# A change to a kernel

A Trainium2 kernel in Tile for eight cores. Each change is traced through the code before it is run; then its result is given, and at the end why.

## The inputs

From the reference program:

~~~python
kernel_name = 'mk_prb_d2_jaxref_r8_7000af'
~~~

The reference program's inputs, by name, type and shape, before any split over the cores:

~~~text
L0_attn_x: bfloat16 [16, 256, 128]
L0_attn_A_log: bfloat16 [128, 16]
L0_attn_D_param: bfloat16 [128]
L0_attn_W_bc: bfloat16 [128, 32]
L0_attn_W_dt: bfloat16 [128, 64]
L0_attn_W_dtproj: bfloat16 [64, 128]
L0_attn_b_dtproj: bfloat16 [128]
L0_ffn_gate_w: bfloat16 [8, 128]
L0_ffn_w1: bfloat16 [8, 128, 512]
L0_ffn_b1: bfloat16 [8, 512]
L0_ffn_w2: bfloat16 [8, 512, 128]
L0_ffn_b2: bfloat16 [8, 128]
L1_attn_W_Q: bfloat16 [128, 128]
L1_attn_W_K: bfloat16 [128, 128]
L1_attn_W_V: bfloat16 [128, 128]
L1_ffn_gamma: bfloat16 [128]
L1_ffn_beta: bfloat16 [128]
L1_ffn_Wg: bfloat16 [8, 128]
L1_ffn_bg: bfloat16 [8]
L1_ffn_W1: bfloat16 [8, 512, 128]
L1_ffn_b1: bfloat16 [8, 512]
L1_ffn_W2: bfloat16 [8, 128, 512]
L1_ffn_b2: bfloat16 [8, 128]
~~~

## The kernel

This version passes the check below.

~~~python
import numpy as np
import ml_dtypes
import concourse.bass as bass
from concourse import mybir
from concourse.libnrt import PhysicalAddress
from concourse.replica_groups import get_dma_mask_from_physical, logical_to_physical_core_id
AF = mybir.ActivationFunctionType
OP = mybir.AluOpType
AX = mybir.AxisListType
F32 = mybir.dt.float32
BF = mybir.dt.bfloat16
E, FO, TT = 8, 4, 4
EPS = 1e-5
NPE = 2
def input_shard_spec():
    return {"L0_attn_x": (("core_a", "core_b", "hbm"), None, None)}
def _constants():
    ident = np.eye(128, dtype=np.float32)
    blocksum = np.zeros((128, 128), np.float32)
    for p in range(128):
        blocksum[p, p // 16 * 16:p // 16 * 16 + 16] = 1.0
    rsum = np.zeros((128, 8), np.float32)
    for p in range(128):
        rsum[p, p // 16] = 1.0
    idb = np.zeros((128, 16, 16), np.float32)
    for p in range(128):
        for j in range(16):
            if j % 8 == p // 16:
                idb[p, p % 16, j] = 1.0
    sel = np.zeros((128, NPE + 1, 128), np.float32)
    sel[:, NPE] = np.eye(128, dtype=np.float32) - 1.0 / 128.0
    for g in range(NPE):
        for m in range(128):
            sel[8 * g + m // 16, g, m] = 1.0
    a = np.concatenate([ident, blocksum, rsum, idb.reshape(128, 256)], axis=1).astype(ml_dtypes.bfloat16)
    return a, sel.reshape(128, (NPE + 1) * 128).astype(ml_dtypes.bfloat16)
def kernel(tc, ins, outs):
    nc = tc.nc
    PSUM = bass.MemoryType.PSUM
    S, SP = nc.scalar, nc.sync
    ET = mybir.EngineType
    x_in = ins["L0_attn_x"]
    out = outs[0]
    ca, cs = _constants()
    cst_d = nc.inline_tensor(ca, name="own_consts")
    sel_d = nc.inline_tensor(cs, name="own_sel")
    ncst = ca.shape[1]
    with (
        tc.tile_pool(name="sb", bufs=1) as sb,
        tc.tile_pool(name="wk", bufs=2) as wk,
        tc.tile_pool(name="pm", bufs=1, space=PSUM) as pm,
        tc.tile_pool(name="px", bufs=1, space=PSUM) as px,
        tc.tile_pool(name="pacc", bufs=1, space=PSUM) as pacc,
    ):
        def T(shape, dt=F32, name=None):
            return sb.tile(shape, dt, name=name)
        o_sb = T([128, TT * 128], BF, "o_sb")
        with tc.manual_schedule(engines={ET.PE, ET.Activation, ET.DVE, ET.Pool}):
            _layers(tc, ins, x_in, cst_d, sel_d, ncst, T, wk, pm, px, pacc, o_sb)
        every = T([128, 8, TT * 128], BF, "every")
        of = out[:, :, :].rearrange("b l d -> (b l) d").rearrange("(r p t) d -> p r (t d)", r=8, t=TT)
        with tc.collective(replica_groups=[list(range(8))], shared_outs=[every[:]], sems=7) as cc:
            for arm in tc.SwitchCoreId([ET.Pool, ET.SP, ET.Activation], n=128):
                base = arm.logical - arm.logical % 8
                rank = arm.logical % 8
                root = logical_to_physical_core_id(base, arm.node_id_4)
                groups = ((1,), (2,), (4,), (5,), (3,), (6,), (7,))
                if rank:
                    recv = cc.sems[[rank in g for g in groups].index(True)]
                    pa = PhysicalAddress.from_phys(root, node_id=arm.node_id_4)
                    cc.remote_dma(every[:, rank], o_sb[:], remote_sem=recv, pid=pa.pnc, routing_id=pa.rid,
                                  dma_engine_mask=get_dma_mask_from_physical(int(arm) % 128, root))
                else:
                    cc.wait_entry_barrier(synchronizes=[every[:]])
                    SP.dma_start(out=of[:, 0], in_=o_sb[:])
                    for n, (g, recv) in enumerate(zip(groups, cc.sems)):
                        total = 0
                        for r in g:
                            src = logical_to_physical_core_id(base + r, arm.node_id_4)
                            total += bin(get_dma_mask_from_physical(src, root)).count("1")
                        own = every[:, g[0]:g[-1] + 1]
                        cc.wait_inc(recv, total, acquire=[own])
                        (S if n % 2 else SP).dma_start(out=of[:, g[0]:g[-1] + 1], in_=own)
def _layers(tc, ins, x_in, cst_d, sel_d, ncst, T, wk, pm, px, pacc, o_sb):
    nc = tc.nc
    PSUM = bass.MemoryType.PSUM
    V, S, G, PE, SP = nc.vector, nc.scalar, nc.gpsimd, nc.tensor, nc.sync
    fl = lambda a: a.rearrange("p t d -> p (t d)")
    x_sb = T([128, TT, 128], BF, "x_sb")
    SP.dma_start(out=x_sb[:], in_=x_in[:, :, :].rearrange("b l d -> (b l) d").rearrange("(p t) d -> p t d", t=TT))
    cst = T([128, ncst], BF, "cst")
    S.dma_start(out=cst[:], in_=cst_d[:, :])
    wdt = T([128, 64], BF, "wdt")
    SP.dma_start(out=wdt[:], in_=ins["L0_attn_W_dt"][:, :])
    wdtp = T([64, 128], BF, "wdtp")
    S.dma_start(out=wdtp[:], in_=ins["L0_attn_W_dtproj"][:, :])
    alog = T([128, 16], BF, "alog")
    SP.dma_start(out=alog[:], in_=ins["L0_attn_A_log"][:, :])
    brow = T([1, 128], BF, "brow")
    SP.dma_start(out=brow[:], in_=ins["L0_attn_b_dtproj"][:].unsqueeze(0))
    wbc = T([128, 32], BF, "wbc")
    SP.dma_start(out=wbc[:], in_=ins["L0_attn_W_bc"][:, :])
    sel = T([128, (NPE + 1) * 128], BF, "sel")
    SP.dma_start(out=sel[:], in_=sel_d[:, :])
    rows = T([19, 128], BF, "rows")
    SP.dma_start(out=rows[0:8, :], in_=ins["L0_ffn_gate_w"][:, :])
    SP.dma_start(out=rows[8:16, :], in_=ins["L1_ffn_Wg"][:, :])
    SP.dma_start(out=rows[16:17, :], in_=ins["L0_attn_D_param"][:].unsqueeze(0))
    SP.dma_start(out=rows[17:18, :], in_=ins["L1_ffn_gamma"][:].unsqueeze(0))
    SP.dma_start(out=rows[18:19, :], in_=ins["L1_ffn_beta"][:].unsqueeze(0))
    b1r = T([16, 512], BF, "b1r")
    SP.dma_start(out=b1r[0:8, :], in_=ins["L0_ffn_b1"][:, :])
    SP.dma_start(out=b1r[8:16, :], in_=ins["L1_ffn_b1"][:, :])
    b2a = T([128, 128], BF, "b2a")
    b2b = T([128, 128], BF, "b2b")
    wbp = T([128, TT, 128], BF, "wbp")
    for z in (b2a, b2b, wbp):
        G.memset(z[:], 0.0)
    SP.dma_start(out=b2a[0:8, :], in_=ins["L0_ffn_b2"][:, :])
    bgr = T([1, 8], BF, "bgr")
    SP.dma_start(out=bgr[:], in_=ins["L1_ffn_bg"][:].unsqueeze(0))
    cg = T([128, 2, 8], F32, "cg")
    w1a = [T([128, 2, 512], BF, f"w1a{i}") for i in range(4)]
    w2a = [T([128, 2, FO, 128], BF, f"w2a{i}") for i in range(4)]
    def load_w0(i):
        SP.dma_start(out=w1a[i][:], in_=ins["L0_ffn_w1"][2 * i:2 * i + 2].rearrange("e p f -> p e f"))
        SP.dma_start(out=w2a[i][:], in_=ins["L0_ffn_w2"][2 * i:2 * i + 2].rearrange("e (p o) d -> p e o d", o=FO))
    load_w0(0)
    ident = cst[:, 0:128]
    blocksum = cst[:, 128:256]
    rsum = cst[:, 256:264]
    idb = cst[:, 264:520].rearrange("p (h j) -> p h j", j=16)
    S.preload_act_table_set("natural_log_exp_and_others")
    ones = T([128, 128], BF, "ones")
    eps = T([128, 2], F32, "eps")
    V.memset(eps[:, 0:1], EPS)
    V.memset(eps[:, 1:2], EPS * EPS)
    V.memset(ones[:], 1.0)
    abar = T([128, 16, 2, 256], F32, "abar")
    V.memset(abar[:].rearrange("p g b l -> p (g b) l")[:, :, 0:1], 0.0)
    st = T([128, TT, 6], F32, "st")
    mv = T([128, TT, 2], F32, "mv")
    for t in range(TT):
        V.bn_stats(st[:, t, :], x_sb[:, t, :])
    for t in range(TT):
        V.bn_aggr(mv[:, t, :], st[:, t, :])
    lnv = T([128, TT], F32, "lnv")
    rstd = T([128, TT], F32, "rstd")
    nmr = T([128, TT], F32, "nmr")
    pad = pacc.tile([128, 128], F32, name="pad", tag="acc")
    def fill(n):
        for _ in range(n):
            PE.matmul(pad[:], lhsT=ones[:], rhs=ones[:], start=True, stop=True)
    fill(22)
    with (
        tc.tile_pool(name="pA", bufs=2, space=PSUM) as pA,
        tc.tile_pool(name="pA1", bufs=1, space=PSUM) as pA1,
    ):
        wdtT_ps = pA1.tile([64, 128], BF, name="wdtT_ps", tag="x")
        PE.transpose(wdtT_ps[:], wdt[:], ident)
        wdtT = T([64, 128], BF, "wdtT")
        S.copy(wdtT[:], wdtT_ps[:])
        S.activation(lnv[:], mv[:, :, 1], AF.Ln, bias=eps[:, 0:1])
        S.activation(rstd[:], lnv[:], AF.Exp, scale=-0.5)
        V.scalar_tensor_tensor(nmr[:], mv[:, :, 0], -1.0, rstd[:], OP.mult, OP.mult)
        xh = T([128, TT, 128], BF, "xh")
        for t in range(TT):
            if t < 3:
                V.tensor_scalar(xh[:, t, :], x_sb[:, t, :], mv[:, t, 0:1], rstd[:, t:t + 1], OP.subtract, OP.mult)
            else:
                S.activation(xh[:, t, :], x_sb[:, t, :], AF.Identity, bias=nmr[:, t:t + 1], scale=rstd[:, t:t + 1])
        xrT_ps = px.tile([128, TT, 128], BF, name="xrT_ps", tag="acx")
        for t in range(TT):
            PE.transpose(xrT_ps[:, t, :], x_sb[:, t, :], ident)
        wc_ps = pA1.tile([128, 128], F32, name="wc_ps", tag="x")
        PE.matmul(wc_ps[:], lhsT=wdtT[:], rhs=wdtp[:], start=True, stop=True)
        wc = T([128, 128], BF, "wc")
        S.copy(wc[:], wc_ps[:])
        expA = T([128, 16], F32, "expA")
        S.activation(expA[:], alog[:], AF.Exp)
        xrT = T([128, TT, 128], BF, "xrT")
        V.tensor_copy(xrT[:], xrT_ps[:])
        xhT_ps = pm.tile([128, TT, 128], BF, name="xhT_ps", tag="m")
        fill(8)
        for t in range(TT):
            PE.transpose(xhT_ps[:, t, :], xh[:, t, :], ident)
        bdt_ps = pA1.tile([128, 1], F32, name="bdt_ps", tag="x")
        PE.matmul(bdt_ps[:], lhsT=brow[:], rhs=ones[0:1, 0:1], start=True, stop=True)
        bdt = T([128, 1], F32, "bdt")
        V.tensor_copy(bdt[:], bdt_ps[:])
        xTn = T([128, 128, TT], BF, "xTn")
        for h in (slice(0, 64), slice(64, 128)):
            S.copy(xTn[:, h, :], xhT_ps[:].rearrange("d t p -> d p t")[:, h, :])
        xTnf = xTn[:].rearrange("d p t -> d (p t)")
        wbr = T([128, 2, 8, 16], BF, "wbr")
        selA = T([128, 128, 16], BF, "selA")
        def mk_selA(q):
            G.tensor_tensor(
                selA[:, 32 * q:32 * q + 32, :],
                ident[:, 32 * q:32 * q + 32].unsqueeze(2).to_broadcast([128, 32, 16]),
                expA[:].unsqueeze(1).to_broadcast([128, 32, 16]),
                OP.mult,
            )
        mk_selA(0)
        G.tensor_copy(wbr[:], wbc[:].rearrange("p (c n) -> p c n", c=2).unsqueeze(2).to_broadcast([128, 2, 8, 16]))
        for q in range(1, 4):
            mk_selA(q)
        selA2 = selA[:].rearrange("p d n -> p (d n)")
        z_ps = [pA.tile([128, 256], F32, name="z_ps", tag="a") for j in range(2)]
        zc = T([128, 512], F32, "zc")
        lz = T([128, 512], F32, "lz")
        delta = T([128, 512], BF, "delta")
        u = T([128, 512], BF, "u")
        hf = [slice(0, 256), slice(256, 512)]
        fill(6)
        rz = T([128, 512], F32, "rz")
        xT = T([128, TT, 128], BF, "xT")
        V.tensor_copy(xT[:], xhT_ps[:])
        for j in range(2):
            PE.matmul(z_ps[j][:], lhsT=wc[:], rhs=xTnf[:, hf[j]], start=True, stop=True)
        for j in range(2):
            S.activation(zc[:, hf[j]], z_ps[j][:], AF.Abs, bias=bdt[:])
            V.tensor_scalar(rz[:, hf[j]], z_ps[j][:], bdt[:], 0.0, OP.add, OP.max)
        fill(6)
        bc_ps = [px.tile([128, 512], F32, name="bc_ps0", tag="acx"), pm.tile([128, 512], F32, name="bc_ps1", tag="m")]
        for c in range(2):
            PE.matmul(bc_ps[c][:], lhsT=wbr[:, c].rearrange("p a n -> p (a n)"), rhs=xTnf, start=True, stop=True)
        fill(4)
        prep_ps = pacc.tile([128, 160], BF, name="prep_ps", tag="acc")
        rowsT_ps = prep_ps[:, 128:147]
        b1T_ps = prep_ps[:, 0:128].rearrange("p (a b) -> p a b", b=16)
        PE.transpose(rowsT_ps, rows[:], ident[:19, :19])
        for fo in range(FO):
            PE.transpose(b1T_ps[:, fo, :], b1r[:].rearrange("e (p o) -> e o p", o=FO)[:, fo, :], ident[:16, :16])
            PE.transpose(b1T_ps[:, FO + fo, :], b1r[:, fo * 128:(fo + 1) * 128], ident[:16, :16])
        for j in range(2):
            S.activation(zc[:, hf[j]], zc[:, hf[j]], AF.Exp, scale=-1.0)
        for j in range(2):
            S.activation(lz[:, hf[j]], zc[:, hf[j]], AF.Ln, bias=1.0)
        cols = T([128, 19], F32, "cols")
        b1T = T([128, 2 * FO, 16], F32, "b1T")
        wgT, dpar, gam, bet = cols[:, 8:16], cols[:, 16:17], cols[:, 17:18], cols[:, 18:19]
        bcr = T([128, 2, 512], BF, "bcr")
        S.copy(bcr[:, 0, :], bc_ps[0][:])
        for j in range(2):
            V.tensor_tensor(delta[:, hf[j]], rz[:, hf[j]], lz[:, hf[j]], OP.add)
        for j in range(2):
            V.tensor_tensor(u[:, hf[j]], delta[:, hf[j]], xTnf[:, hf[j]], OP.mult)
        V.tensor_copy(cols[:], rowsT_ps)
        V.tensor_copy(b1T[:], b1T_ps)
        gwT = T([128, 8], BF, "gwT")
        G.tensor_copy(gwT[:], cols[:, 0:8])
        diagD = T([128, 128], BF, "diagD")
        G.tensor_tensor(diagD[:], ident, dpar.to_broadcast([128, 128]), OP.mult)
        wgg = T([128, 8], F32, "wgg")
        wgh = T([128, 8], BF, "wgh")
        wgl = T([128, 8], BF, "wgl")
        wgb = T([128, 8], BF, "wgb")
        betr = T([128, 128], BF, "betr")
        G.tensor_tensor(wgg[:], wgT, gam.to_broadcast([128, 8]), OP.mult)
        G.tensor_copy(wgh[:], wgg[:])
        G.tensor_tensor(wgl[:], wgg[:], wgh[:], OP.subtract)
        G.tensor_copy(wgb[:], wgT)
        G.tensor_copy(betr[:], bet.to_broadcast([128, 128]))
        u_rep = T([128, 16, 512], BF, "u_rep")
        wqkv = T([128, 3, 128], BF, "wqkv")
        for g in (2, 6, 3, 8, 4, 9, 5, 10, 7, 11, 12, 13, 14, 15):
            SP.dma_start(out=u_rep[:, g, :], in_=u[8 * g:8 * g + 8, :].unsqueeze(1).to_broadcast([8, 16, 512]))
            if g == 10:
                load_w0(1)
            if g == 11:
                for j, n in enumerate(("W_Q", "W_K", "W_V")):
                    SP.dma_start(out=wqkv[:, j, :], in_=ins["L1_attn_" + n][:, :])
        load_w0(2)
        load_w0(3)
        xTf = fl(xT[:])
        b8 = lambda a: a[:].unsqueeze(2).to_broadcast([128, TT, 8])
        POOL_BX = {0: 6, 1: 8, 3: 9, 5: 10, 6: 11, 7: 12, 8: 13, 9: 14, 10: 15}
        bxs = [wk.tile([128, 512], BF, name="bx", tag="bx", bufs=16) for g in range(16)]
        def decay(k):
            s_ps = pA.tile([128, 2, 512], F32, name="s_ps", tag="a")
            for j in range(2):
                g = 2 * k + j
                PE.matmul(s_ps[:, j, :], lhsT=selA2[:, g * 128:(g + 1) * 128], rhs=delta[:], start=True, stop=True)
            S.activation(
                abar[:, 2 * k:2 * k + 2].rearrange("p g b l -> p (g b) l")[:, :, 1:256],
                s_ps[:].rearrange("p g (b l) -> p (g b) l", b=2)[:, :, 1:256],
                AF.Exp, scale=-1.0,
            )
        def decay1(g):
            s_ps = pA.tile([128, 512], F32, name="s_ps", tag="a")
            PE.matmul(s_ps[:], lhsT=selA2[:, g * 128:(g + 1) * 128], rhs=delta[:], start=True, stop=True)
            S.activation(abar[:, g, :, 1:256], s_ps[:].rearrange("p (b l) -> p b l", b=2)[:, :, 1:256], AF.Exp, scale=-1.0)
        def up_(g):
            up = pA1.tile([128, 512], F32, name="up", tag="x")
            PE.matmul(up[:], lhsT=sel[:, g * 128:(g + 1) * 128], rhs=u[:], start=True, stop=True)
            V.tensor_tensor(bxs[g][:], up[:], bcr[:, 0, :], OP.mult)
        def bx_(g, eng):
            eng.tensor_tensor(bxs[g][:], u_rep[:, g, :], bcr[:, 0, :], OP.mult)
        hss = {}
        def scan(g):
            hss[g] = wk.tile([128, 512], BF, name="hs", tag="hs", bufs=6)
            V.tensor_tensor_scan(hss[g][:], abar[:, g].rearrange("p b l -> p (b l)"), bxs[g][:], 0.0, OP.mult, OP.add)
            if g not in (13, 15):
                hx_(g, G)
            if g in POOL_BX:
                bx_(POOL_BX[g], G)
        def hx_(g, eng):
            eng.tensor_tensor(bxs[g][:], hss[g][:], bcr[:, 1, :], OP.mult)
        def ymm(g):
            for t in range(TT):
                PE.matmul(acc[t][:, 8 * g:8 * g + 8], lhsT=bxs[g][:].rearrange("q (p t) -> q t p", t=TT)[:, t, :], rhs=rsum,
                          start=False, stop=False, skip_group_check=True)
        S.copy(bcr[:, 1, :], bc_ps[1][:])
        def router_a(lg, name, gap=lambda: None):
            m8 = T([128, TT, 8], F32, name + "m8")
            for t in range(TT):
                V.max(m8[:, t, :], lg[:, t, :])
            gap()
            ex = T([128, TT, 8], F32, name + "ex")
            V.tensor_tensor(ex[:], lg[:], m8[:, :, 0:1].to_broadcast([128, TT, 8]), OP.subtract)
            mk = T([128, TT, 8], F32, name + "mk")
            V.tensor_tensor(mk[:], lg[:], m8[:, :, 1:2].to_broadcast([128, TT, 8]), OP.is_ge)
            return ex, mk
        def router_b(ex, mk, w_out, epsk, name, gap=lambda: None):
            zs = T([128, TT], F32, name + "zs")
            V.tensor_reduce(zs[:], ex[:], AX.X, OP.add)
            V.tensor_tensor(mk[:], mk[:], ex[:], OP.mult)
            gap()
            ss = T([128, TT], F32, name + "ss")
            V.tensor_reduce(ss[:], mk[:], AX.X, OP.add)
            V.scalar_tensor_tensor(ss[:], zs[:], epsk, ss[:], OP.mult, OP.add)
            V.reciprocal(ss[:], ss[:])
            V.tensor_tensor(w_out[:], mk[:], b8(ss), OP.mult)
            V.tensor_copy(wbp[:, :, 0:8], w_out[:])
            return wbp
        T_wT = {}
        def bias2(wb, b2, name, copy, first=False):
            wT_ps = pm.tile([128, 512], F32, name=name + "wT_ps", tag="m")
            for t in range(TT):
                PE.matmul(wT_ps[:, t * 128:(t + 1) * 128], lhsT=wb[:, t, :], rhs=ident, start=True, stop=True)
            yield
            wT = T_wT[name] = T([128, 512], BF, name + "wT")
            copy(wT[:], wT_ps[:])
            yield
            for t in range(TT):
                PE.matmul(acc[t], lhsT=wT[:, t * 128:(t + 1) * 128], rhs=b2[:], start=first and t % 2 == 0, stop=False, skip_group_check=True)
            yield
        decay1(0)
        up_(0)
        decay1(1)
        decay(1)
        scan(0)
        up_(1)
        bx_(2, V)
        scan(1)
        decay(2)
        lg_ps = pm.tile([128, TT + 1, 8], F32, name="lg_ps", tag="m")
        for t in range(TT):
            PE.matmul(lg_ps[:, t, :], lhsT=xrT[:, t, :], rhs=gwT[:], start=True, stop=True)
        PE.matmul(lg_ps[:, TT, :], lhsT=ones[:], rhs=gwT[:], start=True, stop=True)
        lg0 = T([128, TT, 8], F32, "lg0")
        gs0 = T([128, TT, 8], F32, "gs0")
        V.tensor_tensor(lg0[:], lg_ps[:, 0:TT, :], b8(rstd), OP.mult)
        bx_(3, V)
        V.tensor_tensor(gs0[:], lg_ps[:, TT:TT + 1, :].to_broadcast([128, TT, 8]), b8(nmr), OP.mult)
        scan(2)
        V.tensor_tensor(lg0[:], lg0[:], gs0[:], OP.add)
        bx_(4, V)
        decay(3)
        ex0, mk0 = router_a(lg0, "r0")
        scan(3)
        bx_(5, V)
        scan(4)
        decay(4)
        decay(5)
        decay(6)
        decay(7)
        S.activation(ex0[:], ex0[:], AF.Exp)
        S.preload_act_table_set("gelu_and_others")
        scan(5)
        w0 = T([128, TT, 8], F32, "w0")
        ach = [pacc.tile([128, 2, 128], F32, name="acc0", tag="acc"), px.tile([128, 2, 128], F32, name="acc1", tag="acx")]
        acc = [ach[t // 2][:, t % 2, :] for t in range(TT)]
        H2 = (slice(0, 2), slice(2, 4))
        def add_acc(src, start=False, halves=(0, 1)):
            for h in halves:
                PE.matmul(fl(ach[h][:]), lhsT=ident, rhs=fl(src[:, H2[h]]), start=start, stop=False, skip_group_check=True)
        add_acc(x_sb, start=True)
        for t in range(TT):
            PE.matmul(acc[t], lhsT=xT[:, t, :], rhs=diagD[:], start=False, stop=False, skip_group_check=True)
        st0 = {}
    with (
        tc.tile_pool(name="ph", bufs=3, space=PSUM, reuse_waits="tile") as ph,
        tc.tile_pool(name="po", bufs=2, space=PSUM, reuse_waits="tile") as po,
    ):
        def moe(w1_of, w2_of, xin, bias_of, nm, done, close, step, scaled=None):
            hT, oes, last = {}, {}, None
            def hidden(i):
                e, fo = divmod(i, FO)
                pool, tag = (po, "oe") if i == 3 else (ph, "h")
                h_ps = pool.tile([128, 512], F32, name=nm + "h_ps", tag=tag)
                PE.matmul(h_ps[:], lhsT=w1_of(e, fo), rhs=xin, start=True, stop=True)
                hT[i] = wk.tile([128, 512], BF, name=nm + "hT", tag="hT", bufs=6)
                return S.activation(hT[i][:], h_ps[:], AF.Gelu, bias=bias_of(e, fo))
            for i in range(E * FO + 2):
                if i < E * FO and i != 3:
                    last = hidden(i)
                if i == 2:
                    hidden(3)
                if scaled and i >= (E - 1) * FO:
                    if i < E * FO:
                        scaled(i, hT[i])
                    if i - 2 >= (E - 1) * FO:
                        step(i)
                        continue
                if i >= 2:
                    e, fo = divmod(i - 2, FO)
                    tail = e == E - 1
                    if fo == 0:
                        oes[e] = po.tile([128, TT, 128], F32, name=nm + "oe", tag="oe")
                        part = [oes[e][:, t, :] for t in range(TT)]
                        if tail:
                            part[TT - 1] = pm.tile([128, 128], F32, name=nm + "oex", tag="m")[:]
                    for t in ((3, 0, 1, 2) if tail else range(TT)):
                        PE.matmul(part[t], lhsT=hT[i - 2][:, t * 128:(t + 1) * 128], rhs=w2_of(e, fo),
                                  start=(fo == 0 and (t in (0, 3) if tail else t == 0)), stop=(fo == FO - 1), skip_group_check=True)
                    if fo == FO - 1:
                        if tail:
                            close(part)
                        else:
                            done(e, oes[e])
                step(i)
            return last
        def weigh(oe, w, e):
            tmp = wk.tile([128, TT, 128], BF, name="tmp", tag="tmp", bufs=5)
            V.tensor_tensor(tmp[:], oe[:], w[:, :, e:e + 1].to_broadcast([128, TT, 128]), OP.mult)
            return tmp
        SP.dma_start(out=b2b[0:8, :], in_=ins["L1_ffn_b2"][:, :])
        w1b = [T([128, 1024], BF, f"w1b{i}") for i in range(4)]
        w2b = [T([128, FO, 256], BF, f"w2b{i}") for i in range(4)]
        w1f = ins["L1_ffn_W1"][:, :, :].rearrange("e f d -> (e f) d")
        w2f = ins["L1_ffn_W2"][:, :, :].rearrange("e d f -> (e d) f")
        for i in range(4):
            SP.dma_start_transpose(out=w1b[i][:].unsqueeze(1), in_=w1f[1024 * i:1024 * i + 1024, :])
            SP.dma_start_transpose(out=w2b[i][:], in_=w2f[256 * i:256 * i + 256, :])
        wTr = T([128, 3, 128], BF, "wTr")
        wT1 = T([128, 3, 128], BF, "wT1")
        tmps = {}
        x1 = T([128, TT, 128], F32, "x1")
        tmp3 = T([128, 128], F32, "tmp3")
        def done0(e, oe):
            tmps[e] = weigh(oe, w0, e)
        wB = u_rep[:, 2, :]
        h7 = {}
        def scaled0(i, h):
            h7[i] = h
            if i in (28, 29):
                n = 512 if i == 28 else 256
                G.tensor_tensor(h[:, 0:n], h[:, 0:n], wB[:, 0:n], OP.mult)
            else:
                V.tensor_tensor(h[:], h[:], wB, OP.mult)
        def last0(i, ts=range(TT)):
            for t in ts:
                PE.matmul(acc[t], lhsT=h7[i][:, t * 128:(t + 1) * 128], rhs=w2a[3][:, 1, i - 28, :],
                          start=False, stop=False, skip_group_check=True)
        def comb(e):
            add_acc(tmps[e])
        scans = {5: (7,), 6: (8,), 10: (9,), 13: (10,), 14: (11,), 17: (12,), 20: (13,), 22: (14,)}
        ymms = {3: (2, 3), 7: (4,), 11: (5, 6), 14: (7,), 20: (8,), 23: (9,), 26: (10,), 27: (13,)}
        def step0(i):
            if i == 0:
                st0["wb"] = router_b(ex0, mk0, w0, 1e-9, "r0", lambda: bx_(7, V))
                scan(6)
            for g in scans.get(i, ()):
                scan(g)
                if g == 13:
                    hx_(g, V)
            if i == 29:
                hx_(15, V)
            if i == 1:
                for g in (0, 1):
                    ymm(g)
                cg_ps = pm.tile([128, 2, 8], F32, name="cg_ps", tag="m")
                PE.matmul(cg_ps[:, 0, :], lhsT=betr[:], rhs=wgb[:], start=True, stop=False)
                PE.matmul(cg_ps[:, 0, :], lhsT=ones[0:1, :], rhs=bgr[:], start=False, stop=True)
                PE.matmul(cg_ps[:, 1, :], lhsT=ones[:], rhs=wgh[:], start=True, stop=False)
                PE.matmul(cg_ps[:, 1, :], lhsT=ones[:], rhs=wgl[:], start=False, stop=True)
                st0["cg"] = cg_ps
            if i == 4:
                S.copy(cg[:], st0["cg"][:])
            if i in ymms:
                for g in ymms[i]:
                    ymm(g)
            if i == 15:
                st0["b2"] = bias2(st0["wb"], b2a, "r0", S.copy)
                next(st0["b2"])
            if i in (16, 19):
                next(st0["b2"])
            if i == 16:
                SP.dma_start(out=wB, in_=T_wT["r0"][E - 1:E, :].unsqueeze(1).to_broadcast([1, 128, 512]))
            if i in (11, 19, 25):
                e = {11: 0, 19: 2, 25: 4}[i]
                V.tensor_tensor(tmps[e + 1][:], tmps[e][:], tmps[e + 1][:], OP.add)
            if i == 25:
                scan(15)
            if i in (18, 22):
                comb({18: 1, 22: 3}[i])
            if i == 30:
                ymm(11)
                ymm(12)
            if i == 31:
                comb(5)
                ymm(14)
                last0(28)
                comb(6)
                ymm(15)
                V.tensor_tensor(h7[29][:, 256:512], h7[29][:, 256:512], wB[:, 256:512], OP.mult)
                for ts in ((2, 3), (0, 1)):
                    for u_ in (30, 29, 31):
                        last0(u_, ts)
                S.preload_act_table_set("natural_log_exp_and_others")
            if i == 6:
                st0["qk"] = pm.tile([128, 3, 128], F32, name="qk_ps", tag="m")
                for j in range(3):
                    PE.matmul(st0["qk"][:, j, :], lhsT=wqkv[:, j, :], rhs=ident, start=True, stop=True)
            if i == 8:
                wT_ps = st0["qk"]
                S.copy(wTr[:], wT_ps[:])
            if i == 10:
                wc1 = st0["wc1"] = pm.tile([128, 3, 128], F32, name="wc1_ps", tag="m")
                PE.matmul(wc1[:].rearrange("p a c -> p (a c)"), lhsT=sel[:, NPE * 128:(NPE + 1) * 128],
                          rhs=wTr[:].rearrange("p a c -> p (a c)"), start=True, stop=True)
            if i == 12:
                wT_ps = st0["wc1"]
                S.copy(wT1[:, 0, :], wT_ps[:, 0, :])
                S.copy(wT1[:, 1:3, :].rearrange("p a (d h) -> p a d h", h=16), wT_ps[:, 1:3, :].rearrange("p a (h d) -> p a d h", d=8))
        moe(lambda e, fo: w1a[e // 2][:, e % 2, :].rearrange("p (f o) -> p o f", o=FO)[:, fo, :],
            lambda e, fo: w2a[e // 2][:, e % 2, fo, :],
            xTf, lambda e, fo: b1T[:, fo, e:e + 1], "m0", done0, None, step0, scaled0)
        def transposed(src, name, pool, tag, order=range(TT)):
            ps = pool.tile([128, 512], BF, name=name + "_ps", tag=tag)
            for t in order:
                PE.transpose(ps[:, t * 128:(t + 1) * 128], src[:, t, :], ident)
            return ps
        x1h = T([128, TT, 128], BF, "x1h")
        x1l = T([128, TT, 128], BF, "x1l")
        st2 = T([128, TT, 6], F32, "st2")
        mv2 = T([128, TT, 2], F32, "mv2")
        S.copy(x1h[:, 2:4, :], ach[1][:])
        S.copy(x1h[:, 0:2, :], ach[0][:])
        for t in (2, 3, 0, 1):
            V.bn_stats(st2[:, t, :], acc[t])
        for t in range(TT):
            V.bn_aggr(mv2[:, t, :], st2[:, t, :])
        ln2 = T([128, 2, TT], F32, "ln2")
        rs2 = T([128, TT], F32, "rs2")
        rs3 = T([128, TT], F32, "rs3")
        s2 = T([128, TT], F32, "s2")
        s3 = T([128, TT], F32, "s3")
        pad2 = po.tile([128, 128], F32, name="pad2", tag="oe")
        def fill2(n):
            for _ in range(n):
                PE.matmul(pad2[:], lhsT=ones[:], rhs=ones[:], start=True, stop=True, skip_group_check=True)
        fill2(3)
        x1hT = T([128, 512], BF, "x1hT")
        for h in (1, 0):
            ps = ph.tile([128, 256], BF, name="x1hT_ps", tag="h")
            for t in (0, 1):
                PE.transpose(ps[:, t * 128:(t + 1) * 128], x1h[:, 2 * h + t, :], ident)
            S.copy(x1hT[:, 256 * h:256 * h + 256], ps[:])
        fill2(8)
        S.copy(x1[:, 0:2, :], ach[0][:])
        S.copy(x1[:, 2:4, :], ach[1][:])
        G.tensor_tensor(x1l[:], x1[:], x1h[:], OP.subtract)
        S.activation(ln2[:, 1, :], mv2[:, :, 1], AF.Ln, bias=eps[:, 1:2], scale=1.0 + EPS)
        S.activation(rs3[:], ln2[:, 1, :], AF.Exp, scale=-0.5)
        S.activation(ln2[:, 0, :], mv2[:, :, 1], AF.Ln, bias=eps[:, 0:1])
        S.activation(rs2[:], ln2[:, 0, :], AF.Exp, scale=-0.5)
        xsh = T([128, TT, 128], BF, "xsh")
        r21 = T([128, TT], F32, "r21")
        xp3 = T([128, 128], F32, "xp3")
        lg1 = T([128, TT, 8], F32, "lg1")
        gs1 = T([128, TT, 8], F32, "gs1")
        w1_ = T([128, TT, 8], F32, "w1_")
        qhd = lambda a: a.rearrange("p t (h d) -> p (t h) d", d=8)
        kdh = lambda a: a.rearrange("p t (d h) -> p (t d) h", h=16)
        hd4 = lambda a: a.rearrange("p t (h d) -> p t h d", d=8)
        bq = lambda a: a[:].rearrange("p t h -> p (t h)").unsqueeze(2).to_broadcast([128, 64, 8])
        bk = lambda a: a[:].rearrange("p t d -> p (t d)").unsqueeze(2).to_broadcast([128, 32, 16])
        bt = lambda a: a[:].unsqueeze(2).to_broadcast([128, TT, 128])
        mq = T([128, TT, 16], F32, "mq")
        mk = T([128, TT, 8], F32, "mk")
        zq = T([128, TT, 16], F32, "zq")
        zk = T([128, TT, 8], F32, "zk")
        subq = T([128, TT, 128], F32, "subq")
        subk = T([128, TT, 128], F32, "subk")
        eq = T([128, TT, 128], BF, "eq")
        ek = T([128, TT, 128], BF, "ek")
        sq = T([128, TT, 128], BF, "sq")
        z4 = T([128, 64, 4], F32, "z4")
        z2 = T([128, 64, 2], F32, "z2")
        vt = T([128, TT, 128], BF, "vt")
        ao = T([128, TT, 128], BF, "ao")
        accS = T([128, TT, 128], F32, "accS")
        pre = T([128, TT, 128], F32, "pre")
        def qkv_mm(j, pool=pm, tag="m"):
            ps = pool.tile([128, TT, 128], F32, name="qk_ps", tag=tag)
            for t in range(TT):
                PE.matmul(ps[:, t, :], lhsT=x1hT[:, t * 128:(t + 1) * 128], rhs=wT1[:, j, :], start=True, stop=True)
            return ps
        def logits1():
            lg1_ps = pm.tile([128, TT, 8], F32, name="lg1_ps", tag="m")
            for t in range(TT):
                tk = slice(t * 128, (t + 1) * 128)
                PE.matmul(lg1_ps[:, t, :], lhsT=x1hT[:, tk], rhs=wgh[:], start=True, stop=False)
                PE.matmul(lg1_ps[:, t, :], lhsT=x1hT[:, tk], rhs=wgl[:], start=False, stop=False)
                PE.matmul(lg1_ps[:, t, :], lhsT=x1lT[:, tk], rhs=wgh[:], start=False, stop=True)
            V.tensor_tensor(gs1[:], cg[:, 1:2, :].to_broadcast([128, TT, 8]), b8(s3), OP.mult)
            V.tensor_reduce(zk[:].rearrange("p t d -> p (t d)"), kdh(ek[:]), AX.X, OP.add)
            V.tensor_tensor(gs1[:], gs1[:], cg[:, 0:1, :].to_broadcast([128, TT, 8]), OP.add)
            V.tensor_tensor(lg1[:], lg1_ps[:], b8(rs3), OP.mult)
            V.reciprocal(zk[:], zk[:])
            V.tensor_tensor(lg1[:], lg1[:], gs1[:], OP.add)
            V.reciprocal(zq[:], zq[:])
        xfT = T([128, 512], BF, "xfT")
        x1lT = T([128, 512], BF, "x1lT")
        q_ps = qkv_mm(0, ph, "h")
        k_ps = qkv_mm(1, ph, "h")
        x1lT_ps = transposed(x1l, "x1lT", po, "oe")
        v_ps = qkv_mm(2)
        V.tensor_reduce(mq[:].rearrange("p t h -> p (t h)"), qhd(q_ps[:]), AX.X, OP.max)
        V.scalar_tensor_tensor(s3[:], mv2[:, :, 0], -1.0, rs3[:], OP.mult, OP.mult)
        for t in (3, 2):
            G.tensor_tensor(xp3[:], x1[:, t, :], rs3[:, t:t + 1].to_broadcast([128, 128]), OP.mult)
            G.tensor_tensor(xsh[:, t, :], xp3[:], s3[:, t:t + 1].to_broadcast([128, 128]), OP.add)
        def xsh_(t):
            S.activation(xsh[:, t, :], x1[:, t, :], AF.Identity, bias=s3[:, t:t + 1], scale=rs3[:, t:t + 1])
        xsh_(0)
        for h in (slice(0, 2), slice(2, 4)):
            V.tensor_tensor(qhd(subq[:, h]), qhd(q_ps[:, h]), mq[:, h].rearrange("p t h -> p (t h)").unsqueeze(2).to_broadcast([128, 32, 8]), OP.subtract)
        V.tensor_reduce(mk[:].rearrange("p t d -> p (t d)"), kdh(k_ps[:]), AX.X, OP.max)
        fill2(6)
        for t in range(TT):
            S.activation(eq[:, t, :], subq[:, t, :], AF.Exp, scale=rs2[:, t:t + 1])
        xsh_(1)
        fill2(16)
        xsT_ps = transposed(xsh, "xsT", ph, "h")
        for h in (slice(0, 2), slice(2, 4)):
            V.tensor_tensor(kdh(subk[:, h]), kdh(k_ps[:, h]), mk[:, h].rearrange("p t d -> p (t d)").unsqueeze(2).to_broadcast([128, 16, 16]), OP.subtract)
        for t in range(TT):
            S.activation(ek[:, t, :], subk[:, t, :], AF.Exp, scale=rs2[:, t:t + 1])
        V.tensor_copy(vt[:], v_ps[:])
        V.tensor_copy(x1lT[:], x1lT_ps[:])
        V.tensor_scalar(xfT[:], xsT_ps[:], gam, bet, OP.mult, OP.add)
        G.tensor_tensor(z4[:], qhd(eq[:])[:, :, 0:4], qhd(eq[:])[:, :, 4:8], OP.add)
        G.tensor_tensor(z2[:], z4[:, :, 0:2], z4[:, :, 2:4], OP.add)
        G.tensor_tensor(zq[:].rearrange("p t h -> p (t h)"), z2[:, :, 0], z2[:, :, 1], OP.add)
        V.scalar_tensor_tensor(s2[:], mv2[:, :, 0], -1.0, rs2[:], OP.mult, OP.mult)
        G.tensor_scalar(r21[:], rs2[:], 1.0, None, OP.add)
        G.tensor_tensor(accS[:], x1[:], bt(r21), OP.mult)
        G.tensor_tensor(accS[:], accS[:], bt(s2), OP.add)
        S.preload_act_table_set("gelu_and_others")
        fill2(6)
        def att(t, eng, tag):
            same = {"p2": "p1", "b1": "a1", "b2": "a2"}
            W = lambda shape, n, dt=BF: wk.tile([128] + shape, dt, name=tag + n, tag=tag + same.get(n, n), bufs=1)
            p1 = W([8, 8, 16], "p1")
            eng.tensor_tensor(p1[:], ek[:, t, :].rearrange("p (d h) -> p d h", h=16).unsqueeze(2).to_broadcast([128, 8, 8, 16]),
                              vt[:, t, :].rearrange("p (e h) -> p e h", h=16).unsqueeze(1).to_broadcast([128, 8, 8, 16]), OP.mult)
            yield
            a1 = W([8, 8, 8], "a1")
            eng.tensor_tensor(a1[:], p1[:, :, :, 0:8], p1[:, :, :, 8:16], OP.add)
            yield
            a2 = W([8, 8, 4], "a2")
            eng.tensor_tensor(a2[:], a1[:, :, :, 0:4], a1[:, :, :, 4:8], OP.add)
            yield
            a3 = W([8, 8, 2], "a3")
            eng.tensor_tensor(a3[:], a2[:, :, :, 0:2], a2[:, :, :, 2:4], OP.add)
            yield
            te = W([8, 8], "te")
            eng.tensor_tensor(te[:].rearrange("p e d -> p d e"), a3[:, :, :, 0], a3[:, :, :, 1], OP.add)
            yield
            p2 = W([16, 8, 8], "p2")
            eng.tensor_tensor(p2[:], sq[:, t, :].rearrange("p (h d) -> p h d", d=8).unsqueeze(2).to_broadcast([128, 16, 8, 8]),
                              te[:].unsqueeze(1).to_broadcast([128, 16, 8, 8]), OP.mult)
            yield
            b1 = W([16, 8, 4], "b1")
            eng.tensor_tensor(b1[:], p2[:, :, :, 0:4], p2[:, :, :, 4:8], OP.add)
            yield
            b2 = W([16, 8, 2], "b2")
            eng.tensor_tensor(b2[:], b1[:, :, :, 0:2], b1[:, :, :, 2:4], OP.add)
            yield
            eng.tensor_tensor(ao[:, t, :].rearrange("p (h e) -> p h e", e=8), b2[:, :, :, 0], b2[:, :, :, 1], OP.add)
            yield
        def done1(e, oe):
            if e < 6:
                tmps[e] = weigh(oe, w1_, e)
                if e < 5:
                    G.tensor_tensor(accS[:], accS[:], tmps[e][:], OP.add)
            else:
                for t in range(TT):
                    V.scalar_tensor_tensor(pre[:, t, :], oe[:, t, :], w1_[:, t, e:e + 1], pre[:, t, :], OP.mult, OP.add)
        def close1(oe):
            S.activation(tmp3[:], oe[3], AF.Identity, scale=w1_[:, 3, E - 1:E])
            G.tensor_tensor(o_sb[:, 384:512], tmp3[:], pre[:, 3, :], OP.add)
            for t in range(TT - 1):
                V.scalar_tensor_tensor(o_sb[:, t * 128:(t + 1) * 128], oe[t], w1_[:, t, E - 1:E], pre[:, t, :], OP.mult, OP.add)
        st1 = {}
        attq = []
        pops = {6: 1, 7: 1, 8: 1, 9: 2, 10: 2, 11: 2, 12: 1, 13: 1, 14: 1, 15: 1, 17: 2, 18: 2, 19: 1, 20: 1, 21: 1, 22: 1, 23: 1}
        def step1(i):
            if i == 1:
                fill2(8)
            if i == 2:
                ex1, mk1 = st1["ra"]
                S.activation(ex1[:], ex1[:], AF.Tanh, scale=0.5)
                first = lambda: next(st1["first"])
                V.tensor_scalar(ex1[:], ex1[:], -1.0, 1.0, OP.mult, OP.add)
                first()
                V.reciprocal(ex1[:], ex1[:])
                first()
                V.tensor_scalar(ex1[:], ex1[:], 2.0, -1.0, OP.mult, OP.add)
                first()
                st1["wb"] = router_b(ex1, mk1, w1_, 1e-8, "r1", first)
            if i == 0:
                logits1()
                st1["ra"] = router_a(lg1, "r1", lambda: V.tensor_tensor(zk[:], zk[:], b8(rs2), OP.mult))
                pool = att(3, G, "g")
                for n, _ in enumerate(pool):
                    if n == 0:
                        G.tensor_tensor(qhd(sq[:]), qhd(eq[:]), bq(zq), OP.mult)
                        G.tensor_tensor(hd4(sq[:]), hd4(sq[:]), zk[:].unsqueeze(2).to_broadcast([128, TT, 16, 8]), OP.mult)
                gens = [att(t, V, f"v{t}") for t in range(3)]
                st1["first"] = gens[0]
                next(gens[0])
                order = [gens[1], gens[2]] * 5 + [gens[0], gens[1]] * 4 + [gens[2]] * 4
                attq.extend(order)
            for _ in range(pops.get(i, 0)):
                if attq:
                    next(attq.pop(0), None)
            if i == 12:
                st1["b2"] = bias2(st1["wb"], b2b, "r1", V.tensor_copy, first=True)
                next(st1["b2"])
            if i in (14, 18):
                next(st1["b2"])
            if i == 27:
                while attq:
                    next(attq.pop(0), None)
                add_acc(ao)
            if i == 28:
                comb(5)
                for h in (1, 0):
                    V.tensor_tensor(pre[:, H2[h]], ach[h][:], accS[:, H2[h]], OP.add)
        moe(lambda e, fo: w1b[e // 2][:, (e % 2) * 512 + fo * 128:(e % 2) * 512 + (fo + 1) * 128],
            lambda e, fo: w2b[e // 2][:, fo, (e % 2) * 128:(e % 2 + 1) * 128],
            xfT[:], lambda e, fo: b1T[:, FO + fo, 8 + e:9 + e], "m1", done1, close1, step1)
~~~

## The check

Each version is built for the chip and then run in the instruction-level simulator with its race detector on. The run must end, and the outputs must be finite and agree with the reference within bounds. A version can fail by a data race, a semaphore race, a deadlock, NaN or inf, wrong values, a read of memory that it has not written, or a refusal by the build. The simulator fills memory that was never written with NaN and refuses most reads of bytes that still belong to an earlier tile. Tile gives a tile its slot at its first write; tiles of one tag take their slots in the order in which the code first writes them, while other ready work may be reordered; a deadlock over slots is found when the kernel is built.

## Change 1, to the kernel above

~~~diff
--- before.py
+++ after.py
@@ -458,8 +458,14 @@
             if i in (28, 29):
                 n = 512 if i == 28 else 256
                 G.tensor_tensor(h[:, 0:n], h[:, 0:n], wB[:, 0:n], OP.mult)
+            elif i == 30:
+                V.tensor_tensor(h[:], h[:], wB, OP.mult)
             else:
-                V.tensor_tensor(h[:], h[:], wB, OP.mult)
+                for k in (29, 31, 31):
+                    n = slice(0, 256) if k == 31 and len(h7) == 5 else slice(256, 512)
+                    V.tensor_tensor(h7[k][:, n], h7[k][:, n], wB[:, n], OP.mult)
+                    if k == 31:
+                        h7[32] = None
         def last0(i, ts=range(TT)):
             for t in ts:
                 PE.matmul(acc[t], lhsT=h7[i][:, t * 128:(t + 1) * 128], rhs=w2a[3][:, 1, i - 28, :],
@@ -499,8 +505,8 @@
                 next(st0["b2"])
             if i == 16:
                 SP.dma_start(out=wB, in_=T_wT["r0"][E - 1:E, :].unsqueeze(1).to_broadcast([1, 128, 512]))
-            if i in (11, 19, 25):
-                e = {11: 0, 19: 2, 25: 4}[i]
+            if i in (11, 19):
+                e = {11: 0, 19: 2}[i]
                 V.tensor_tensor(tmps[e + 1][:], tmps[e][:], tmps[e + 1][:], OP.add)
             if i == 25:
                 scan(15)
@@ -510,15 +516,16 @@
                 ymm(11)
                 ymm(12)
             if i == 31:
+                comb(4)
                 comb(5)
                 ymm(14)
                 last0(28)
                 comb(6)
                 ymm(15)
-                V.tensor_tensor(h7[29][:, 256:512], h7[29][:, 256:512], wB[:, 256:512], OP.mult)
-                for ts in ((2, 3), (0, 1)):
-                    for u_ in (30, 29, 31):
-                        last0(u_, ts)
+                last0(30)
+                last0(29)
+                last0(31, (2, 3))
+                last0(31, (0, 1))
                 S.preload_act_table_set("natural_log_exp_and_others")
             if i == 6:
                 st0["qk"] = pm.tile([128, 3, 128], F32, name="qk_ps", tag="m")
@@ -551,8 +558,6 @@
         S.copy(x1h[:, 0:2, :], ach[0][:])
         for t in (2, 3, 0, 1):
             V.bn_stats(st2[:, t, :], acc[t])
-        for t in range(TT):
-            V.bn_aggr(mv2[:, t, :], st2[:, t, :])
         ln2 = T([128, 2, TT], F32, "ln2")
         rs2 = T([128, TT], F32, "rs2")
         rs3 = T([128, TT], F32, "rs3")
@@ -571,7 +576,9 @@
             S.copy(x1hT[:, 256 * h:256 * h + 256], ps[:])
         fill2(8)
         S.copy(x1[:, 0:2, :], ach[0][:])
-        S.copy(x1[:, 2:4, :], ach[1][:])
+        for t in range(TT):
+            V.bn_aggr(mv2[:, t, :], st2[:, t, :])
+        V.tensor_copy(x1[:, 2:4, :], ach[1][:])
         G.tensor_tensor(x1l[:], x1[:], x1h[:], OP.subtract)
         S.activation(ln2[:, 1, :], mv2[:, :, 1], AF.Ln, bias=eps[:, 1:2], scale=1.0 + EPS)
         S.activation(rs3[:], ln2[:, 1, :], AF.Exp, scale=-0.5)
@@ -637,13 +644,13 @@
         def xsh_(t):
             S.activation(xsh[:, t, :], x1[:, t, :], AF.Identity, bias=s3[:, t:t + 1], scale=rs3[:, t:t + 1])
         xsh_(0)
+        xsh_(1)
         for h in (slice(0, 2), slice(2, 4)):
             V.tensor_tensor(qhd(subq[:, h]), qhd(q_ps[:, h]), mq[:, h].rearrange("p t h -> p (t h)").unsqueeze(2).to_broadcast([128, 32, 8]), OP.subtract)
         V.tensor_reduce(mk[:].rearrange("p t d -> p (t d)"), kdh(k_ps[:]), AX.X, OP.max)
         fill2(6)
         for t in range(TT):
             S.activation(eq[:, t, :], subq[:, t, :], AF.Exp, scale=rs2[:, t:t + 1])
-        xsh_(1)
         fill2(16)
         xsT_ps = transposed(xsh, "xsT", ph, "h")
         for h in (slice(0, 2), slice(2, 4)):
@@ -696,8 +703,10 @@
         def done1(e, oe):
             if e < 6:
                 tmps[e] = weigh(oe, w1_, e)
-                if e < 5:
+                if e < 3:
                     G.tensor_tensor(accS[:], accS[:], tmps[e][:], OP.add)
+                elif e > 3:
+                    V.tensor_tensor(tmps[e][:], tmps[e][:], tmps[e - 1][:], OP.add)
             else:
                 for t in range(TT):
                     V.scalar_tensor_tensor(pre[:, t, :], oe[:, t, :], w1_[:, t, e:e + 1], pre[:, t, :], OP.mult, OP.add)
@@ -742,13 +751,13 @@
             if i == 12:
                 st1["b2"] = bias2(st1["wb"], b2b, "r1", V.tensor_copy, first=True)
                 next(st1["b2"])
-            if i in (14, 18):
+            if i in (13, 19):
                 next(st1["b2"])
             if i == 27:
                 while attq:
                     next(attq.pop(0), None)
+            if i == 28:
                 add_acc(ao)
-            if i == 28:
                 comb(5)
                 for h in (1, 0):
                     V.tensor_tensor(pre[:, H2[h]], ach[h][:], accS[:, H2[h]], OP.add)
~~~

### Trace

1. Hunks in order.
   - `scaled0`: i==30 is split out. The else arm loops `k in (29, 31, 31)` over column halves of `h7[k]` and inserts `h7[32] = None`.
   - `step0`: the pair add at i==25 is dropped.
   - `step0` at i==31: `comb(4)` is added, the scaling of `h7[29][:, 256:512]` leaves, and the `last0` order changes. Banks are `acc0`, `acc1`.
   - `bn_aggr` moves below `fill2(8)`, and the copy of `x1[:, 2:4]` goes from ScalarE to VectorE.
   - `xsh_(1)` moves up, before `subq`.
   - `done1`: `accS` takes e 0 to 2. VectorE chains `tmps` for e 4 and 5 (tag `tmp`, 5 buffers).
   - `step1`: `bias2` steps move from 14, 18 to 13, 19. `add_acc(ao)` moves from 27 to 28.

2. `scaled0`, run by hand. `moe` calls `scaled` for i from 28 to 31, and `h7[i] = h` comes first.
   - i=28: GpSimd scales columns 0:512.
   - i=29: GpSimd scales 0:256.
   - i=30: VectorE scales the whole tile.
   - i=31: the dict holds keys 28, 29, 30, 31, so its length is 4.
     - k=29: the `and` fails on k, n is 256:512, and the other half of `h7[29]` is scaled.
     - First k=31: length 4, n is 256:512; then `h7[32] = None` makes the length 5.
     - Second k=31: length 5, n is 0:256.

   Each half of tiles 29 and 31 is multiplied exactly once. The odd-looking `len(h7) == 5` is therefore a half selector that works.

3. Does key 32 reach anything? `last0` indexes only 28, 30, 29, 31, and nothing iterates `h7`. It is inert.

4. Are the scaled halves ready for `last0`? In `moe`, at i=31 `scaled(i, hT[i])` runs before `step(i)`, so all multiplies are traced before the `last0` matmuls read them, and Tile emits the waits. The GpSimd half of tile 29 and the VectorE half are disjoint columns. `hT` has 6 buffers; tiles 28 to 31 occupy four, and the next `hT` tiles belong to layer 1, traced after those reads. The operands are bf16 SBUF starting at partition 0, so the quadrant warning on two-input VectorE instructions in the Trainium skill's VectorE page does not apply.

5. Layer-0 combination. Before, `tmps[5]` held 4+5 and `comb(5)` added it. Now i==25 leaves `tmps[4]` and `tmps[5]` separate, and `comb(4)`, `comb(5)`, `comb(6)` add each. Expert sum: `comb(1)`=0+1, `comb(3)`=2+3, then 4, 5, 6, and expert 7 through `last0`. Every expert appears once.

6. Does the longer life of `tmps[4]` jam the 5 slots of `tmp`? Layer-0 first writes: e 0..4 take slots 0..4. e=5 (i=25) reuses slot 0, whose last reader was the add at i=11. e=6 (i=29) reuses slot 1, last read by `comb(1)` at i=18. `tmps[4]` sits in slot 4 until i=31 of layer 0. Layer 1: e=0 takes slot 2 (read at i=19), e=1 slot 3 (`comb(3)`, i=22), e=2 slot 4, after `comb(4)`. All releases precede in program order, so no cycle arises.

7. The `last0` order at i=31: `last0(28)`, then 30, 29, 31 for t 2,3, and 31 for t 0,1. Four tiles times four token blocks makes 16 matmuls, as before. All use `start=False` onto banks opened by `add_acc(x_sb, start=True)`. The PSUM page says a matmul without `first_mm` adds where the bit is set; each half was fully written by the opening 256-column matmul, so these add.

8. `bn_aggr` move. Who reads `mv2` first? The line `S.activation(ln2[:, 1, :], mv2[:, :, 1], ...)`, still below the new loop; between the old and new places stand only tile declarations, fills, transposes and copies of `x1h`, none of which touch `mv2`. The values are written before that read.

9. `V.tensor_copy(x1[:, 2:4, :], ach[1][:])`: one PSUM input, fp32, SBUF output; legal for VectorE. ScalarE reads `ach[0]` at about this time, which is the other tile and so another bank. The earlier ScalarE copy of `ach[1]` into `x1h` shares the bank, but Tile serializes same-bank accesses of two engines. The next writer of that bank is the layer-1 `bias2` matmul with `start=True` for t=2; Tile records the new VectorE reader and the PE waits. `G.tensor_tensor(x1l...)` follows both halves.

10. Could the VectorE queue stall in a ring here? It runs bn_stats, bn_aggr, copy, each needing only finished `acc` and ScalarE's `x1h` copies, which precede everything that waits on `mv2`. No ring.

11. `xsh_(1)` reads `x1[:, 1]`, `s3` and `rs3`. `s3` is written by `V.scalar_tensor_tensor(s3[:], ...)` above `xsh_(0)`, so both are ready. It writes only block 1; `transposed(xsh...)` stays below. ScalarE then runs the `eq` exponentials, which wait on VectorE's `subq`; that VectorE work does not wait on `xsh`.

12. `done1`. e=0,1,2: `accS += tmps[e]`. e=3: the tile is only written. e=4: `tmps[4] += tmps[3]`. e=5: `tmps[5] += tmps[4]`, so it holds 3+4+5. `comb(5)` adds that, e=6 goes into `pre`, e=7 through `close1`. Complete, none twice. Does `tmps[e - 1]` at e=4 hit a layer-0 entry? No: `tmps[3]` was rebound at e=3. Slots: e=3 takes 0, e=4 takes 1, and e=5 takes slot 2, freed by GpSimd's add of `tmps[0]`, which depends on earlier work only. The extra bf16 roundings number two, of the kind the layer-0 pair sums already carry.

13. `bias2` for layer 1: i=12 PE writes `wT_ps`, i=13 VectorE copies, i=19 PE adds with `first=True`, starting both banks. Is anything added into `acc` before 19? `add_acc(ao)` and `comb(5)` are at 28, so no sum is cleared. The next `pm` tag `m` tile is `oex` at i=30, after the copy.

14. i=28: `ao` is drained at 27 by `while attq`; block 3 comes from GpSimd at i=0. `comb(5)` needs `tmps[5]`, written at i=5·4+3+2=25. Then `pre` reads `ach[h]` and `accS`, one PSUM operand each. `done1(6)` updates `pre` at i=29, after it. The order holds.

15. Weighing. The sums are the same, every moved read still has its writer above it, no slot ring appears, and the opening `start` matmuls stay first. The riskiest new access is the VectorE read of `ach[1]`, closed by Tile's same-bank ordering against ScalarE and the later PE start. What remains is a small rounding shift in layer 1. The forecast is that the version passes.

Verdict before the run: it passes the check (chance of passing: 91 in 100).

### Result

The version passed the check.

## Why change 1 passed

A near version read memory that it had not written, or went out of bounds:

~~~text
concourse.bass_interp.WorkerFailure: Worker process crashed during simulation: 1 (exit code 1), 2 (exit code 1), 3 (exit code 1), 4 (exit code 1), 5 (exit code 1), 6 (exit code 1), 7 (exit code 1), 8 (exit code 1)
Worker 1 raised RuntimeError: Attempt to read data for sbuf tensor pre_999 (id: 187) accessed memory that's uninitialized
(The other workers' errors are in this exception's `raised`, and on stderr.)
~~~

From that version to this one:

~~~diff
--- before.py
+++ after.py
@@ -759,5 +759,4 @@
             if i == 28:
                 add_acc(ao)
-            if i == 29:
                 comb(5)
                 for h in (1, 0):
~~~

The easiest place to break is the order around `pre`. In layer 1, `done1` for e=6 runs `V.scalar_tensor_tensor(pre[:, t, :], oe[:, t, :], w1_[:, t, e:e + 1], pre[:, t, :], OP.mult, OP.add)`, which reads `pre`. The first write of `pre` is `V.tensor_tensor(pre[:, H2[h]], ach[h][:], accS[:, H2[h]], OP.add)` in `step1`.

Inside `moe` the tail of a trip calls `done(e, oes[e])` before `step(i)`. Expert 6 closes at i=29, since 29-2=27 gives e=6, fo=3. So `pre` must be written by the step of i=28 at the latest. The version does that: `add_acc(ao)`, `comb(5)` and the two writes of `pre` all stand under `if i == 28:`.

The near version put `if i == 29:` before `comb(5)`. There `done1` for e=6 is issued ahead of the write, and the message reports a read of uninitialised `pre_999`. It names no instruction; the first read is likely that `scalar_tensor_tensor` at t=0. The removed line is the only difference.

The rule comes from the code's own call order: Tile keeps the order in which conflicting accesses are traced and cannot move a later write in front of a read of the same bytes. The other sums are complete, and each moved read has its writer above it.

On a chip. No chip run of this version is shown, and a pass in the simulator leaves that open.

The trace in hindsight. The forecast was right. Step 14 decided it: `pre` is written in the step of i=28 and "`done1(6)` updates `pre` at i=29, after it"; recounted, 29-2=27 is e=6, fo=3.

Step 8 is false in "only tile declarations, fills, transposes and copies of `x1h`": `S.copy(x1[:, 0:2, :], ach[0][:])` also stands there, though it leaves `mv2` alone.

Step 14 is false in "`ao` is drained at 27 by `while attq`": `attq` gets 22 entries and `pops` takes 22 by i=23, so that loop finds it empty. `ao` is complete earlier, and the order still holds.

Step 15 is false in "a small rounding shift in layer 1": layer 0 shifts too, because `tmps[4]` and `tmps[5]` are no longer summed in bf16. It also ranked the read of `ach[1]` as the riskiest, while the near version broke at `pre`.

The result settles the doubts over slots, `h7` and rounding for the checker only.

To carry over. When the first write of a buffer moves between trips of a pipelined loop, check whether the consumer's callback in that trip is called before or after the step that writes, and count the trip in which that consumer first runs.
